# Attention phase: x chunks double-buffered across x_in and x_norm, normalised in place, with row statistics, scales and normalisation moved to earlier steps

A Trainium2 kernel in raw Bass, reviewed for correctness before it was run.

## The reference

~~~python
import numpy as np
import jax
import jax.numpy as jnp
def _softmax(x, axis=-1):
    return jax.nn.softmax(x, axis=axis)
def _gelu(x):
    return jax.nn.gelu(x, approximate=True)
def _silu(x):
    return jax.nn.silu(x)
def _sigmoid(x):
    return jax.nn.sigmoid(x)
def _layernorm(x, axis=-1, eps=1e-05):
    m = jnp.mean(x, axis=axis, keepdims=True)
    v = jnp.var(x, axis=axis, keepdims=True)
    return (x - m) / jnp.sqrt(v + eps)
def _scatter_add(tgt, idx, src, axis=0):
    return tgt.at[idx].add(src)
def _segment_sum(src, seg, n):
    return jax.ops.segment_sum(src, seg, n)
kernel_name = 'mk_flamingo_gated_d1_seqx_r2_f6197a'
def setup_inputs(seed: int=0):
    np.random.seed(seed)
    _w = jnp.asarray
    def _rec_inputs():
        import jax
        import jax.numpy as jnp
        _rk = jax.random.key(seed)
        x = -0.0005207 + 1.001 * jax.random.normal(jax.random.fold_in(_rk, 1), (2, 2048, 512), jnp.float32)
        _lenS = 2048 - jax.random.randint(jax.random.fold_in(_rk, 7), (2,), 0, max(1, 2048 // 4) + 1, jnp.int32)
        _lenS2 = 128 - jax.random.randint(jax.random.fold_in(_rk, 8), (2,), 0, max(1, 128 // 4) + 1, jnp.int32)
        _ctx_1024P = jax.random.normal(jax.random.fold_in(_rk, 11), (2, 16, 512), jnp.float32)
        _ctx_1024c = jax.random.dirichlet(jax.random.fold_in(_rk, 511), 0.3 * jnp.ones((16,), jnp.float32), (2, 128))
        _ctx_1024t = jnp.einsum('bsk,bkd->bsd', _ctx_1024c, _ctx_1024P)
        _ctx_1024t = _ctx_1024t * jax.lax.rsqrt(jnp.mean(jnp.square(_ctx_1024t)) + 1e-12) * 0.953939
        ctx_1024 = -1.52775e-05 + 0.999936 * (_ctx_1024t + 0.3 * jax.random.normal(jax.random.fold_in(_rk, 611), (2, 128, 512), jnp.float32))
        _validS = jnp.arange(2048)[None, :] < _lenS[:, None]
        _validS2 = jnp.arange(128)[None, :] < _lenS2[:, None]
        _causal = jnp.tril(jnp.ones((2048, 2048), dtype=bool))
        mask_BxS2_ik0 = jnp.where(jnp.broadcast_to(_validS2[:, :], (2, 128)), 0, 1).astype(jnp.int32)
        _g = jax.random.normal(jax.random.fold_in(_rk, 9001), (2, 1), jnp.float32)
        _g = jnp.sign(_g) * jnp.maximum(jnp.abs(_g), 1.0) + (_g == 0) * 1.0
        g_xattn = _g[0]
        g_ffn = _g[1]
        return (x, ctx_1024, mask_BxS2_ik0, g_xattn, g_ffn)
    x, ctx_1024, mask_BxS2_ik0, g_xattn, g_ffn = _rec_inputs()
    def _L0_xattn_setup():
        import jax, jax.numpy as jnp
        import numpy as np
        DIM = 512
        HEADS = 16
        HEAD_DIM = DIM // HEADS
        SCALE = HEAD_DIM ** (-0.5)
        MASK_FILL = -1000000000.0
        def layer_norm(x, gamma, beta, eps=1e-05):
            mu = jnp.mean(x, axis=-1, keepdims=True)
            var = jnp.var(x, axis=-1, keepdims=True)
            return (x - mu) * jax.lax.rsqrt(var + eps) * gamma + beta
        key = jax.random.key(seed)
        ks = jax.random.split(key, 10)
        B, N1, N2, C = (8, 128, 2048, DIM)
        s = C ** (-0.5)
        return {'x': jax.random.normal(ks[0], (B, N1, C), jnp.float32), 'kv': jax.random.normal(ks[1], (B, N2, C), jnp.float32), 'padding_mask': jax.random.randint(ks[2], (B, N2), 0, 2, jnp.int32), 'w_q': jax.random.normal(ks[3], (C, C), jnp.float32) * s, 'w_kv': jax.random.normal(ks[4], (C, 2 * C), jnp.float32) * s, 'w_proj': jax.random.normal(ks[5], (C, C), jnp.float32) * s, 'b_proj': jnp.zeros((C,), jnp.float32), 'g_x': jnp.ones((C,), jnp.float32), 'b_x': jnp.zeros((C,), jnp.float32), 'g_kv': jnp.ones((C,), jnp.float32), 'b_kv': jnp.zeros((C,), jnp.float32)}
    _L0_xattn_all = _L0_xattn_setup()
    _L0_xattn_in = {k: v for k, v in _L0_xattn_all.items() if k in ('w_q', 'w_kv', 'w_proj', 'b_proj', 'g_x', 'b_x', 'g_kv', 'b_kv')}
    del _L0_xattn_all
    def _L0_ffn_setup():
        import jax, jax.numpy as jnp
        import numpy as np
        B, S, H, F, G = (8, 1024, 512, 2048, 128)
        EPS = 1e-05
        def _dequant(q, scales, g):
            K, N = q.shape
            w = (q.astype(jnp.float32) - 128.0).reshape(K // g, g, N) * scales[:, None, :]
            return w.reshape(K, N)
        key = jax.random.key(seed)
        ks = jax.random.split(key, 8)
        x = jax.random.normal(ks[0], (B, S, H), dtype=jnp.float32)
        ln_gamma = jnp.ones((H,), jnp.float32)
        ln_beta = jnp.zeros((H,), jnp.float32)
        fc1_q = jax.random.randint(ks[1], (H, F), 0, 128, dtype=jnp.int32)
        fc2_q = jax.random.randint(ks[2], (F, H), 0, 128, dtype=jnp.int32)
        fc1_scales = jax.random.uniform(ks[3], (H // G, F), jnp.float32) * 0.02 + 0.001
        fc2_scales = jax.random.uniform(ks[4], (F // G, H), jnp.float32) * 0.02 + 0.001
        fc1_bias = jax.random.normal(ks[5], (F,), jnp.float32) * 0.02
        fc2_bias = jax.random.normal(ks[6], (H,), jnp.float32) * 0.02
        return {'x': x, 'ln_gamma': ln_gamma, 'ln_beta': ln_beta, 'fc1_q': fc1_q, 'fc1_scales': fc1_scales, 'fc1_bias': fc1_bias, 'fc2_q': fc2_q, 'fc2_scales': fc2_scales, 'fc2_bias': fc2_bias}
    _L0_ffn_all = _L0_ffn_setup()
    _L0_ffn_in = {k: v for k, v in _L0_ffn_all.items() if k in ('ln_gamma', 'ln_beta', 'fc1_q', 'fc1_scales', 'fc1_bias', 'fc2_q', 'fc2_scales', 'fc2_bias')}
    del _L0_ffn_all
    return {'x': x, 'ctx_1024': ctx_1024, 'mask_BxS2_ik0': mask_BxS2_ik0, 'g_xattn': g_xattn, 'g_ffn': g_ffn, 'L0_xattn_w_q': _L0_xattn_in['w_q'], 'L0_xattn_w_kv': _L0_xattn_in['w_kv'], 'L0_xattn_w_proj': _L0_xattn_in['w_proj'], 'L0_xattn_b_proj': _L0_xattn_in['b_proj'], 'L0_xattn_g_x': _L0_xattn_in['g_x'], 'L0_xattn_b_x': _L0_xattn_in['b_x'], 'L0_xattn_g_kv': _L0_xattn_in['g_kv'], 'L0_xattn_b_kv': _L0_xattn_in['b_kv'], 'L0_ffn_ln_gamma': _L0_ffn_in['ln_gamma'], 'L0_ffn_ln_beta': _L0_ffn_in['ln_beta'], 'L0_ffn_fc1_q': _L0_ffn_in['fc1_q'], 'L0_ffn_fc1_scales': _L0_ffn_in['fc1_scales'], 'L0_ffn_fc1_bias': _L0_ffn_in['fc1_bias'], 'L0_ffn_fc2_q': _L0_ffn_in['fc2_q'], 'L0_ffn_fc2_scales': _L0_ffn_in['fc2_scales'], 'L0_ffn_fc2_bias': _L0_ffn_in['fc2_bias']}
def reference(x, ctx_1024, mask_BxS2_ik0, g_xattn, g_ffn, L0_xattn_w_q, L0_xattn_w_kv, L0_xattn_w_proj, L0_xattn_b_proj, L0_xattn_g_x, L0_xattn_b_x, L0_xattn_g_kv, L0_xattn_b_kv, L0_ffn_ln_gamma, L0_ffn_ln_beta, L0_ffn_fc1_q, L0_ffn_fc1_scales, L0_ffn_fc1_bias, L0_ffn_fc2_q, L0_ffn_fc2_scales, L0_ffn_fc2_bias):
    import jax
    import jax.numpy as jnp
    def _L0_xattn_ref(x, kv, padding_mask, w_q, w_kv, w_proj, b_proj, g_x, b_x, g_kv, b_kv):
        import jax, jax.numpy as jnp
        import numpy as np
        DIM = 512
        HEADS = 16
        HEAD_DIM = DIM // HEADS
        SCALE = HEAD_DIM ** (-0.5)
        MASK_FILL = -1000000000.0
        def layer_norm(x, gamma, beta, eps=1e-05):
            mu = jnp.mean(x, axis=-1, keepdims=True)
            var = jnp.var(x, axis=-1, keepdims=True)
            return (x - mu) * jax.lax.rsqrt(var + eps) * gamma + beta
        B, N1, C = x.shape
        N2 = kv.shape[1]
        xn = layer_norm(x, g_x, b_x)
        kvn = layer_norm(kv, g_kv, b_kv)
        q = (xn @ w_q).reshape(B, N1, HEADS, HEAD_DIM).transpose(0, 2, 1, 3)
        kv_proj = (kvn @ w_kv).reshape(B, N2, 2, HEADS, HEAD_DIM).transpose(2, 0, 3, 1, 4)
        k, v = (kv_proj[0], kv_proj[1])
        attn = jnp.einsum('bhqd,bhkd->bhqk', q, k) * SCALE
        mask = padding_mask[:, None, None, :]
        attn = jnp.where(mask == 0, MASK_FILL, attn)
        attn = jax.nn.softmax(attn, axis=-1)
        out = jnp.einsum('bhqk,bhkd->bhqd', attn, v)
        out = out.transpose(0, 2, 1, 3).reshape(B, N1, C)
        return out @ w_proj + b_proj
    def _L0_ffn_ref(x, ln_gamma, ln_beta, fc1_q, fc1_scales, fc1_bias, fc2_q, fc2_scales, fc2_bias):
        import jax, jax.numpy as jnp
        import numpy as np
        B, S, H, F, G = (8, 1024, 512, 2048, 128)
        EPS = 1e-05
        def _dequant(q, scales, g):
            K, N = q.shape
            w = (q.astype(jnp.float32) - 128.0).reshape(K // g, g, N) * scales[:, None, :]
            return w.reshape(K, N)
        residual = x
        mu = jnp.mean(x, axis=-1, keepdims=True)
        var = jnp.mean(jnp.square(x - mu), axis=-1, keepdims=True)
        h = (x - mu) * jax.lax.rsqrt(var + EPS) * ln_gamma + ln_beta
        hf = h.reshape(-1, H)
        w1 = _dequant(fc1_q, fc1_scales, G)
        y = hf @ w1 + fc1_bias
        y = jax.nn.silu(y)
        w2 = _dequant(fc2_q, fc2_scales, G)
        z = y @ w2 + fc2_bias
        return residual + 0.5 * z.reshape(residual.shape)
    x = x + jnp.tanh(g_xattn[0]) * _L0_xattn_ref(_layernorm(x, axis=-1), ctx_1024, mask_BxS2_ik0, L0_xattn_w_q, L0_xattn_w_kv, L0_xattn_w_proj, L0_xattn_b_proj, L0_xattn_g_x, L0_xattn_b_x, L0_xattn_g_kv, L0_xattn_b_kv)
    x = x + jnp.tanh(g_ffn[0]) * _L0_ffn_ref(_layernorm(x, axis=-1), L0_ffn_ln_gamma, L0_ffn_ln_beta, L0_ffn_fc1_q, L0_ffn_fc1_scales, L0_ffn_fc1_bias, L0_ffn_fc2_q, L0_ffn_fc2_scales, L0_ffn_fc2_bias)
    return x
_drawn_inputs = setup_inputs
def setup_inputs(seed=0):
    import zlib
    import numpy as np
    out = dict(_drawn_inputs(seed))
    spreads = {'L0_xattn_b_proj': (0.0, 0.8),
     'L0_xattn_g_x': (1.0, 0.6),
     'L0_xattn_b_x': (0.0, 2.0),
     'L0_xattn_g_kv': (1.0, 0.6),
     'L0_xattn_b_kv': (0.0, 0.8),
     'L0_ffn_ln_gamma': (1.0, 0.2),
     'L0_ffn_ln_beta': (0.0, 0.1)}
    factors = {'L0_ffn_fc1_bias': 64.0, 'L0_ffn_fc2_bias': 64.0}
    for name, (base, spread) in spreads.items():
        noise = np.random.default_rng([zlib.crc32(name.encode()), seed]).standard_normal(out[name].shape)
        drawn = base * np.exp(spread * noise) if base else spread * noise
        out[name] = jnp.asarray(drawn.astype(out[name].dtype))
    for name, factor in factors.items():
        out[name] = (out[name] * factor).astype(out[name].dtype)
    return out
~~~

## The kernel before

This version passed the check below.

Parts that the change does not touch are left out, as marked.

~~~python
from contextlib import ExitStack
import numpy as np
import concourse.bass as bass
from concourse import mybir
F32 = mybir.dt.float32
F32R = mybir.dt.float32r
F16 = mybir.dt.float16
BF16 = mybir.dt.bfloat16
I32 = mybir.dt.int32
ALU = mybir.AluOpType
ACT = mybir.ActivationFunctionType
AX = mybir.AxisListType
P = 128
HEAD = 32
HG = P // HEAD
CHUNK = 512
EPS = 1e-5
FILL = -1e9
V_RANGE = 16384.0
def after(eng, semaphore, count):
    if not isinstance(count, int) or count > 0:
        eng.wait_ge(semaphore, count)
def build(nc, x, ctx, mask, g_xattn, g_ffn, w_q, w_kv, w_proj, b_proj, g_x, b_x, g_kv, b_kv,
          ln_gamma, ln_beta, fc1_q, fc1_scales, fc1_bias, fc2_q, fc2_scales, fc2_bias, out):
    B, S, D = x.shape
    KEYS = ctx.shape[1]
    F = fc1_q.shape[1]
    KB = D // P
    FB = F // P
    TT = CHUNK // P
    NCHUNK = B * S // CHUNK
    SCALE = HEAD ** -0.5
# ... lines 33 to 36 left out
    x1_dram = nc.dram_tensor("x1_dram", (B, S, D), F32, kind="Internal").ap()
    q_dram = [nc.dram_tensor(f"q_dram{n}", (2, P, CHUNK), F32, kind="Internal").ap() for n in range(2)]
# ... lines 39 to 42 left out
    with ExitStack() as whole:
        def sb(name, shape, dt, scope=whole):
            return scope.enter_context(nc.sbuf_tensor(name, shape, dt))
# ... lines 46 to 66 left out
        GROUP = 4
        w1_loaded, w2_loaded = ([whole.enter_context(nc.semaphore(f"w{w}_loaded{n}")) for n in range(FB // GROUP)]
                                for w in (1, 2))
        x1_stored = [whole.enter_context(nc.semaphore(f"x1_stored{n}")) for n in range(2)]
        with ExitStack() as raw:
            s1_raw, q1_raw, s2_raw, q2_raw = (
                raw.enter_context(nc.sbuf_tensor(name, shape, dt)) for name, shape, dt in (
# ... lines 74 to 91 left out
        w_ready, w_hi_ready, w1_ready, w2_ready = (
            whole.enter_context(nc.semaphore(n)) for n in ("w_ready", "w_hi_ready", "w1_ready", "w2_ready"))
# ... lines 94 to 146 left out
def split_product(nc, out, stationary, moving, blocks=None):
    n = len(stationary)
    for k in blocks or range(n):
        (s_hi, s_lo), (m_hi, m_lo) = stationary[k], moving[k]
        nc.tensor.matmul(out, s_hi, m_hi, start=(k == 0), stop=False)
        nc.tensor.matmul(out, s_hi, m_lo, start=False, stop=False)
        last = nc.tensor.matmul(out, s_lo, m_hi, start=False, stop=(k == n - 1))
    return last
def attention(nc, env):
    g = env.get
    eps, pause, pool_pause, x1_stored = g("eps"), g("pause"), g("pool_pause"), g("x1_stored")
    (wq_hi, wq_lo, wp_hi, wp_lo, k_hi, k_pack, v_parts, fill_col, scale16, bp_rows, max_row, ident, expo,
     gx_c, bx_c, gkv_c, bkv_c, x_chunks, x_tiles, x1_tiles, ctx, mask, cols, gates, half_gate, b2_rows) = (g(n) for n in (
         "wq_hi", "wq_lo", "wp_hi", "wp_lo", "k_hi", "k_pack", "v_parts", "fill_col", "scale16", "bp_rows",
         "max_row", "ident", "expo", "gx_c", "bx_c", "gkv_c", "bkv_c", "x_chunks", "x_tiles", "x1_tiles", "ctx", "mask",
         "cols", "gates", "half_gate", "b2_rows"))
    B, D, KB, FB, TT, KEYS, NCHUNK, SCALE = (g(n) for n in ("B", "D", "KB", "FB", "TT", "KEYS", "NCHUNK", "SCALE"))
    maxima, q_dram, all_ones = g("maxima"), g("q_dram"), g("all_ones")
    (x_in, x_norm, xt_f, xt_hi, xt_lo, stats, mean_var, ln_a, ln_r1, ln_b, ln_c, ln_r2, ln_s2, ln_r, u_scale, lng_c, lnb_c,
     x1_chunks) = (g(n) for n in ("x_in", "x_norm", "xt_f", "xt_hi", "xt_lo", "stats", "mean_var", "ln_a", "ln_r1", "ln_b",
                                  "ln_c", "ln_r2", "ln_s2", "ln_r", "u_scale", "lng_c", "lnb_c", "x1_chunks"))
    vectors = [g(n) for n in ("g_x", "b_x", "g_kv", "b_kv", "ln_gamma", "ln_beta", "fc1_bias")]
    NV = 6 * KB + FB
    UNITS = NCHUNK * KB
    PER = 2 * KB
    LOOPS = UNITS // PER
    AHEAD = KB + 2
    FIRST, LAST = -2 * KB, UNITS + 6
    PACK = 3 * HEAD + 1
    with ExitStack() as scope:
        def sb(name, shape, dt):
            return scope.enter_context(nc.sbuf_tensor(name, shape, dt))
        def sem(name):
            return scope.enter_context(nc.semaphore(name))
# ... lines 181 to 183 left out
        with ExitStack() as early:
            def tmp(name, shape, dt):
                return early.enter_context(nc.sbuf_tensor(name, shape, dt))
# ... lines 187 to 213 left out
        def psum(name):
            return scope.enter_context(nc.psum_tensor(name, [P, 512], F32))
# ... lines 216 to 218 left out
        ps_qm = psum("ps_qm")
        ps_xp = psum("ps_xp")
        ps_ctx, ps_cols = ps_max, ps_o
        ps_k, ps_v = [ps_s[0], ps_s[1], ps_den, ps_max[0]], [ps_o, ps_den]
        (vec_loaded, ctx_loaded, mask_loaded, gate_loaded, wk_loaded, wv_loaded, wq_loaded, wp_loaded, bias_loaded, ident_ready,
         pool_step, dve_step, vec_t, cols_ready, tanh_ready, ctx_stats, ctx_rstd, ctx_normed, ctx_turned, ctx_t_ready,
         k_done, k_taken, minus_ones, v_done, wq_hi_ready, wq_lo_ready, wp_hi_ready, wp_lo_ready, bias_scaled,
         fill_ready, k_top_ready, k_rest_ready, k_hi_loaded, k_pack_loaded, v_first, v_bounded, v_summed, v_scaled, v_ready,
         wp_scaled, setup_over) = (sem(n) for n in (
             "vec_loaded", "ctx_loaded", "mask_loaded", "gate_loaded", "wk_loaded", "wv_loaded", "wq_loaded", "wp_loaded",
             "bias_loaded", "ident_ready", "pool_step", "dve_step", "vec_t", "cols_ready", "tanh_ready", "ctx_stats",
             "ctx_rstd", "ctx_normed", "ctx_turned", "ctx_t_ready", "k_done", "k_taken", "minus_ones", "v_done",
             "wq_hi_ready", "wq_lo_ready", "wp_hi_ready", "wp_lo_ready", "bias_scaled", "fill_ready", "k_top_ready",
             "k_rest_ready", "k_hi_loaded", "k_pack_loaded", "v_first", "v_bounded", "v_summed", "v_scaled", "v_ready", "wp_scaled",
             "setup_over"))
        x_loaded = sem("x_loaded")
        res_loaded = [sem("res_loaded0"), sem("res_loaded1")]
        last_res_loaded = [sem(f"last_res_loaded{n}") for n in range(2)]
        q_stored, q_packed, max_packed = ([sem(f"{name}{n}") for n in range(2)] for name in ("q_stored", "q_packed", "max_packed"))
        (stats_some, stats_ready, ln_step, rstd_ready, norm_ready, xt_turned, xt_f_ready, xt_hi_ready, xt_lo_ready,
         q_done, q_hi_ready, q_lo_ready, max_done, max_taken, max_turned, max_row_ready, s_done,
         p_f_ready, p_hi_ready, p_lo_dve, p_lo_pool, pv_done, den_turned, den_inv_t, den_inv, o_f_ready, o_hi_ready, o_lo_ready,
         proj_done, x1_ready, res_biased) = (sem(n) for n in (
             "stats_some", "stats_ready", "ln_step", "rstd_ready", "norm_ready", "xt_turned", "xt_f_ready",
             "xt_hi_ready", "xt_lo_ready", "q_done", "q_hi_ready", "q_lo_ready", "max_done",
             "max_taken", "max_turned", "max_row_ready", "s_done", "p_f_ready", "p_hi_ready", "p_lo_dve",
             "p_lo_pool", "pv_done", "den_turned", "den_inv_t", "den_inv", "o_f_ready", "o_hi_ready", "o_lo_ready", "proj_done", "x1_ready",
             "res_biased"))
        def real(i, k, n):
            return not isinstance(i, int) or 0 <= PER * i + k < n
        def before_in_slot(i, k):
            return PER // 2 * i + k // 2
        def head_rows(j):
            return slice(HEAD * j, HEAD * (j + 1))
        def every_step(eng, step, setup):
            for k in range(FIRST, PER):
                if k in setup:
                    setup[k]()
                step(0, k)
            with eng.Fori(1, LOOPS - 1) as i:
                for k in range(PER):
                    step(i, k)
            for k in range(LAST - PER * (LOOPS - 1)):
                step(LOOPS - 1, k)
        def load_vectors(eng, which):
            for n in which:
                v, at = vectors[n], n * KB
                eng.dma_start(vec_rows[at:at + v.shape[0] // P, :], v.rearrange("(n p) -> n p", p=P)).then_inc(vec_loaded, 16)
        def in_tail(i, k):
            return isinstance(i, int) and PER * i + k >= UNITS - 3
        def lo_counts(i, k):
            v = PER * i + k
            more = max(0, v + 1 - (UNITS - 3)) if isinstance(i, int) else 0
            return HG // 2 * (v + 1 + more), HG // 2 * (v + 1 - more)
        def lo_taken(i, k, j):
            v = PER * i + k
            if in_tail(i, k):
                return p_lo_dve, lo_counts(i, k - 1)[0] + j + 1
            return p_lo_dve if j < HG // 2 else p_lo_pool, HG // 2 * v + j % (HG // 2) + 1
        def last_pair(i, k):
            return isinstance(i, int) and PER * i + k >= UNITS - 2
        def residual(i, k):
            return xt_f[k % 2][:, :] if last_pair(i, k) else x_res[k % 2][:, :]
        def proj_bank(i, k):
            return ps_qm if not real(i, k + KB, UNITS) and k % 2 else ps_xp
        block = scope.enter_context(nc.Block())
        @block.sync
        def _(sp):
            def load_x(i, c):
                if real(i, KB * c, UNITS + KB):
                    n = 2 * i + c
                    source = x_chunks[c % 2, i + c // 2, :, :, :] if real(i, KB * c, UNITS) else x1_chunks[0, 0, :, :, :]
                    if not real(i, KB * c, UNITS):
                        for stored in x1_stored:
                            sp.wait_ge(stored, 16 * TT // 2)
                    sp.lower_val(source.offset * 4)
                    after(sp, norm_ready, TT * n)
                    sp.dma_start(x_in[:, :, :], source).then_inc(x_loaded, 16)
            def step(i, k):
                if real(i, k + 1, UNITS):
                    pack_queries(i, k + 1)
                if k == FIRST:
                    load_x(i, 0)
                if k % KB == 2:
                    load_x(i, k // KB + 3)
                tile = k - 4
                if isinstance(i, int) and PER * i + tile == 0:
                    sp.wait_ge(wq_lo_ready, 2)
                    sp.wait_ge(wp_lo_ready, 2)
                if real(i, k, UNITS) and PER * i + k == UNITS - 2:
                    sp.wait_ge(xt_lo_ready, UNITS + KB)
                    for n in range(2):
                        sp.dma_start(xt_f[n][:, :], x_tiles[(NCHUNK - 1) % 2, (NCHUNK - 1) // 2, KB - 2 + n, :, :]
                                     ).then_inc(last_res_loaded[n], 16)
                if real(i, tile, UNITS) and not last_pair(i, tile):
                    c, t = tile // KB, tile % KB
                    source = x_tiles[c % 2, i + c // 2, t, :, :]
                    sp.lower_val(source.offset * 4)
                    after(sp, x1_ready, PER * i + tile - 1)
                    sp.dma_start(x_res[t % 2][:, :], source).then_inc(res_loaded[t % 2], 16)
                tile = k - 6
                if real(i, tile, UNITS):
# ... lines 321 to 374 left out
            setup = {-8: load_context, -7: load_weights, -3: pack_keys}
            for k in range(FIRST, LAST):
                if k in setup:
                    setup[k]()
                step(0, k)
        @block.tensor
        def _(pe):
            def queries(i, k, blocks):
# ... lines 383 to 390 left out
                if KB - 1 in blocks:
                    last.then_inc(q_done, 1)
            def scores_for_max(i, k, tiles):
                v, b, m = PER * i + k, (k // KB) % 2, k % KB
                after(pe, q_hi_ready, v + 1)
                for t in tiles:
                    after(pe, max_taken, TT * v + t - 1)
                    if t == 1:
                        after(pe, max_row_ready, v)
                    nc.tensor.matmul(ps_max[t % 2][:, :], q_hi[k % 2][:, t * P:(t + 1) * P],
                                     k_hi[:, m, b, :, :].rearrange("p j n -> p (j n)"),
                                     start=True, stop=True).then_inc(max_done, 1)
            def turn_maxima(i, k):
                v = PER * i + k
                after(pe, max_taken, TT * (v + 1))
                for t in range(TT):
                    last = nc.tensor.transpose(ps_max[1][0:HG, t * P:(t + 1) * P], maxima[k % 2][:, t, :], ident[:, :])
                last.then_inc(max_turned, 1)
            def scores(i, k, j):
# ... lines 410 to 413 left out
                after(pe, p_hi_ready, HG * v + j - 1)
                nc.tensor.matmul(ps_s[j % 2][:, :], k_pack[0:PACK, j, m, b * KEYS:(b + 1) * KEYS], q_pack[k % 2][0:PACK, j, :],
                                 start=True, stop=True).then_inc(s_done, 1)
            def weighted_values(i, k):
# ... lines 418 to 423 left out
                for n, (part, probs) in enumerate(terms):
                    for j in range(HG):
                        h = HG * m + j
                        nc.tensor.matmul(ps_o[HEAD * j:HEAD * (j + 1), :], part[:, b, h * HEAD:(h + 1) * HEAD], probs[j][:, :],
                                         start=(n == 0), stop=(n == len(terms) - 1))
                for n, probs in enumerate((p_hi, p_lo)):
                    for j in range(HG):
                        last = nc.tensor.matmul(ps_den[HEAD * j:HEAD * (j + 1), :], scale16[:, :], probs[j][:, :],
                                                start=(n == 0), stop=(n == 1))
                last.then_inc(pv_done, 1)
            def turn_x(i, k):
                job, n = PER * i + k, k % KB
                after(pe, norm_ready, TT * (2 * i + k // KB + 1))
                after(pe, xt_f_ready, job)
                after(pe, x1_ready, job - AHEAD - 5)
                for t in range(TT):
                    last = nc.tensor.transpose(ps_xp[:, t * P:(t + 1) * P], x_norm[:, t, n * P:(n + 1) * P], ident[:, :])
                last.then_inc(xt_turned, 1)
            def project(i, k, blocks):
                tile, c, t = PER * i + k, (k // KB) % 2, k % KB
                chunk = 2 * i + k // KB
                after(pe, o_hi_ready, KB * chunk + max(blocks) + 1)
                after(pe, o_lo_ready, KB * chunk + max(blocks) + 1)
                if 0 in blocks:
                    after(pe, x1_ready, tile if real(i, k + KB - 1, UNITS) else tile - 1)
                    turned = tile + 5 + AHEAD + 1
                    after(pe, xt_f_ready, min(turned, UNITS + KB) if isinstance(i, int) else turned)
                tokens = slice(t * P, (t + 1) * P)
                last = split_product(nc, proj_bank(i, k)[:, :], [(o_hi[c][:, n, tokens], o_lo[c][:, n, tokens]) for n in range(KB)],
                                     [(wp_hi[:, n, :], wp_lo[:, n, :]) for n in range(KB)], blocks)
                if KB - 1 in blocks:
                    last.then_inc(proj_done, 1)
            def step(i, k):
# ... lines 457 to 471 left out
                if real(i, k, UNITS):
                    scores(i, k, 0)
                    scores(i, k, 1)
                if real(i, k - 5, UNITS) and not real(i, k - 5 + KB, UNITS):
                    if k % 2:
                        for blocks in (first, second):
# ... lines 478 to 488 left out
            def turn_context():
                pe.wait_ge(ident_ready, 1)
                pe.wait_ge(vec_loaded, 16 * len(vectors))
                nc.tensor.transpose(ps_cols[:, 0:NV], vec_rows[:, :], ident[0:NV, 0:NV]).then_inc(vec_t, 1)
                pe.wait_ge(ctx_normed, 1)
                for k in range(KB):
                    if k >= 2:
                        pe.wait_ge(ctx_t_ready, k - 1)
                    for b in range(B):
                        last = nc.tensor.transpose(ps_ctx[k % 2][:, b * KEYS:(b + 1) * KEYS], ctx_sb[:, b, k * P:(k + 1) * P],
                                                   ident[:, :])
                    last.then_inc(ctx_turned, 1)
                pe.wait_ge(ctx_t_ready, KB)
            def keys(m):
                pe.wait_ge(wk_loaded, 16)
                for k in range(KB):
                    last = nc.tensor.matmul(ps_k[m][:, 0:B * KEYS], wkv[:, k, m * P:(m + 1) * P], ctx_t[:, k, :],
                                            start=(k == 0), stop=(k == KB - 1))
                last.then_inc(k_done, 1)
# ... lines 508 to 510 left out
            def values():
                pe.wait_ge(wv_loaded, 16)
                pe.wait_ge(cols_ready, 1)
                for b in range(B):
                    if b == 1:
                        pe.wait_ge(k_taken, 3)
                    for k in range(KB):
                        last = nc.tensor.matmul(ps_v[b][:, :], ctx_t[:, k, b * KEYS:(b + 1) * KEYS], wkv[:, k, D:2 * D],
                                                start=(k == 0), stop=(k == KB - 1))
                    last.then_inc(v_done, 1)
# ... lines 521 to 523 left out
            def first_scores():
                pe.wait_ge(v_bounded, 1)
                nc.tensor.matmul(ps_s[0][:, 0:1], all_ones[:, 0:P], v_bound[:, :], start=True, stop=True).then_inc(v_summed, 1)
                pe.wait_ge(v_scaled, 1)
                pe.wait_ge(k_pack_loaded, 16 * 3 * HG)
# ... lines 529 to 538 left out
        def _(act):
# ... lines 540 to 544 left out
            def probabilities(i, k, j):
                v, b = PER * i + k, (k // KB) % 2
                if isinstance(i, int) and v == 0 and j == 0:
                    act.wait_ge(fill_ready, 1)
                    act.wait_ge(setup_over, 2)
# ... lines 550 to 575 left out
            def step(i, k):
# ... lines 577 to 585 left out
                if real(i, k - 1, UNITS):
                    outputs_hi(i, k - 1)
                if isinstance(i, int):
                    last_steps(PER * i + k)
            def small_loads():
# ... lines 591 to 634 left out
        def _(dve):
            def take_max(i, k, tiles):
                v = PER * i + k
                after(dve, max_turned, v - 1)
                for t in tiles:
                    after(dve, max_done, TT * v + t + 1)
                    nc.vector.reduce_max(maxima[k % 2][:, t, :], ps_max[t % 2][:, :].rearrange("p (j n) -> p j n", j=HG),
# ... lines 642 to 663 left out
                nc.vector.tensor_tensor(o_f[k % 2][:, :], ps_o[:, :], inv_den[:, :], ALU.mult).then_inc(o_f_ready, 1)
            def probabilities_lo(i, k, j):
                v = PER * i + k
                if isinstance(i, int) and v == 0 and j == 0:
                    dve.wait_ge(setup_over, 2)
                after(dve, p_f_ready, HG * v + j + 1)
                after(dve, p_hi_ready, HG * v + j + 1)
                nc.vector.tensor_tensor(p_lo[j][:, :], p_f[j][:, :], p_hi[j][:, :], ALU.subtract).then_inc(p_lo_dve, 1)
            def add_residual(i, k):
                tile = PER * i + k
                after(dve, proj_done, tile + 1)
                after(dve, res_biased, tile + 1)
                if real(i, k - 2, UNITS):
                    after(dve, x1_stored[k % 2], 8 * (tile - k % 2))
                nc.vector.tensor_tensor(x1_out[k % 2][:, :], proj_bank(i, k)[:, :], residual(i, k), ALU.add).then_inc(x1_ready, 1)
            def row_stats(i, c):
                if not real(i, KB * c, UNITS + KB):
                    return
                chunk = 2 * i + c
                after(dve, x_loaded, 16 * (chunk + 1))
                for t in range(TT):
                    nc.vector.bn_stats(stats[:, t, :], x_in[:, t, :]).then_inc(stats_some, 1)
                after(dve, rstd_ready, chunk)
                after(dve, stats_some, TT * (chunk + 1))
                nc.vector.memset(pause[:, :], 0.0)
                for t in range(TT):
                    last = nc.vector.bn_aggr(mean_var[:, t, :], stats[:, t, :])
                last.then_inc(stats_ready, 1)
            def normalise_rows(i, c):
                if not real(i, KB * c, UNITS + KB):
                    return
                chunk = 2 * i + c
                after(dve, rstd_ready, chunk + 1)
                after(dve, stats_ready, chunk + 1)
                after(dve, xt_turned, KB * chunk)
                for t in range(TT):
                    nc.vector.tensor_scalar(x_norm[:, t, :], x_in[:, t, :], mean_var[:, t, 0:1], ln_r[:, t:t + 1],
                                            ALU.subtract, ALU.mult).then_inc(norm_ready, 1)
            def step(i, k):
                if real(i, k + 1, UNITS):
                    take_max(i, k + 1, (0, 1))
                if real(i, k - 6, UNITS):
                    add_residual(i, k - 6)
                if real(i, k + 1, UNITS):
                    take_max(i, k + 1, (2, 3))
                if real(i, k + 2, UNITS):
                    queries_lo(i, k + 2)
                if k % KB == 0 and k != -KB:
                    row_stats(i, k // KB + 2)
                if k % KB == 1:
                    normalise_rows(i, k // KB + 2)
                if real(i, k - 1, UNITS):
                    invert_sums(i, k - 1)
                if real(i, k, UNITS):
                    probabilities_lo(i, k, 0)
                    probabilities_lo(i, k, 1)
                if real(i, k - 1, UNITS):
                    normalise(i, k - 1)
                if real(i, k, UNITS) and in_tail(i, k):
                    probabilities_lo(i, k, 2)
                    probabilities_lo(i, k, 3)
                if isinstance(i, int):
                    last_steps(PER * i + k)
            done = [0]
            def link(ins):
                done[0] += 1
                ins.then_inc(dve_step, 1)
                dve.wait_ge(dve_step, done[0])
            def context_rows():
                nc.vector.memset(k_hi[:, :, :, :, :].bitcast(F32), 0.0)
                dve.wait_ge(ctx_loaded, 16)
                for b in range(B):
                    last = nc.vector.bn_stats(ctx_bn[:, b, :], ctx_sb[:, b, :])
                link(last)
                for b in range(B):
# ... lines 739 to 757 left out
            def key_parts():
                dve.wait_ge(wq_hi_ready, 1)
                half = slice(0, KB // 2)
                nc.vector.tensor_tensor(wq_lo[:, half, :], wq_raw[:, half, :], wq_hi[:, half, :].bitcast(F32),
                                        ALU.subtract).then_inc(wq_lo_ready, 1)
                for m in range(KB):
# ... lines 764 to 801 left out
            def last_steps(u):
                if u in (UNITS + 1, UNITS + 3):
                    dve.wait_ge(proj_done, UNITS - KB)
                    g("weights")(dve, 0, (u - UNITS) // 2)
            every_step(dve, step, {-8: context_rows, -7: masks, -4: lambda: [key_parts(), row_stats(0, 1), key_means()], -1: value_bound, 0: value_parts})
        @block.gpsimd
        def _(pool):
            def bias_residual(i, k):
                tile = PER * i + k
                if last_pair(i, k):
                    pool.wait_ge(last_res_loaded[k % 2], 16)
                else:
                    after(pool, res_loaded[k % 2], 8 * (tile - k % 2) + 16)
                nc.gpsimd.tensor_tensor(residual(i, k), residual(i, k), bp_rows[:, :], ALU.add).then_inc(res_biased, 1)
# ... lines 816 to 828 left out
            def probabilities_lo(i, k, j):
                v = PER * i + k
                if isinstance(i, int) and v == 0 and j == 2:
                    pool.wait_ge(setup_over, 2)
                after(pool, p_f_ready, HG * v + j + 1)
                after(pool, p_hi_ready, HG * v + j + 1)
                nc.gpsimd.tensor_tensor(p_lo[j][:, :], p_f[j][:, :], p_hi[j][:, :], ALU.subtract).then_inc(p_lo_pool, 1)
            def row_scales(i, c):
                if not real(i, KB * c, UNITS + KB):
                    return
                chunk = 2 * i + c
                after(pool, stats_ready, chunk + 1)
                after(pool, norm_ready, TT * chunk)
                var = mean_var[:, :, 1]
                nc.gpsimd.tensor_tensor(ln_a[:, :], var, eps[:, :], ALU.add).then_inc(ln_step, 1)
                after(pool, ln_step, 6 * chunk + 1)
# ... lines 845 to 850 left out
                nc.gpsimd.tensor_tensor(ln_a[:, :], ln_c[:, :], eps[:, :], ALU.add).then_inc(ln_step, 1)
                after(pool, ln_step, 6 * chunk + 5)
                nc.gpsimd.tensor_tensor(ln_r2[:, :], ln_a[:, :], expo[:, 0, :], ALU.pow).then_inc(ln_step, 1)
                after(pool, ln_step, 6 * chunk + 6)
                nc.gpsimd.tensor_tensor(ln_r[:, :], ln_r1[:, :], ln_r2[:, :], ALU.mult).then_inc(rstd_ready, 1)
                if not real(i, KB * c, UNITS):
                    pool.wait_ge(tanh_ready, 2)
                    nc.gpsimd.tensor_tensor(ln_s2[:, :], ln_a[:, :], expo[:, 1, :], ALU.pow).then_inc(ln_step, 1)
                    after(pool, ln_step, 6 * chunk + 7)
                    nc.gpsimd.tensor_tensor(u_scale[:, :], ln_s2[:, :], gates[:, 1:2].to_broadcast([P, TT]), ALU.mult)
            def step(i, k):
                if real(i, k + AHEAD, UNITS + KB):
                    x_lo(i, k + AHEAD)
                if real(i, k - 5, UNITS):
                    bias_residual(i, k - 5)
                if k % KB == 0 and k != -KB:
                    row_scales(i, k // KB + 2)
                if real(i, k, UNITS) and not in_tail(i, k):
                    probabilities_lo(i, k, 2)
                    probabilities_lo(i, k, 3)
                if real(i, k - 1, UNITS):
                    outputs_lo(i, k - 1)
            done = [0]
            def link(ins):
                done[0] += 1
                ins.then_inc(pool_step, 1)
                pool.wait_ge(pool_step, done[0])
            def constants():
                link(nc.gpsimd.memset(ident[:, :], 0.0))
                nc.gpsimd.affine_select(out=ident[:, :], in_=ident[:, :], compare_op=ALU.not_equal, fill=1.0, base=0,
                                        pattern=[[-1, P]], channel_multiplier=1).then_inc(ident_ready, 1)
                nc.gpsimd.memset(all_ones[:, :], 1.0)
                nc.gpsimd.memset(expo[:, 1, :], 0.5)
                nc.gpsimd.memset(eps[:, :], EPS)
                link(nc.gpsimd.memset(expo[:, 0, :], -0.5))
                nc.gpsimd.memset(k_pack[3 * HEAD:PACK, :, :, :].bitcast(F32), -1.0).then_inc(minus_ones, 1)
                pool.wait_ge(minus_ones, 1)
                pool.wait_ge(ctx_stats, 1)
# ... lines 889 to 895 left out
            def second_scales():
                row_scales(0, 1)
            def projection_weights_lo(blocks):
                pool.wait_ge(wp_hi_ready, 1)
# ... lines 900 to 909 left out
def feed_forward(nc, env):
    g = env.get
    eps, pause, act_pause = g("eps"), g("pause"), g("act_pause")
    (gates, half_gate, expo, b2_rows, ident, lng_c, lnb_c, b1_c, x1_chunks, out_chunks, fc2_q, fc2_scales, s1_raw, q1_raw,
     s2_raw, q2_raw, load_w1, load_w2, w1_loaded, w2_loaded) = (g(n) for n in (
         "gates", "half_gate", "expo", "b2_rows", "ident", "lng_c", "lnb_c", "b1_c", "x1_chunks", "out_chunks",
         "fc2_q", "fc2_scales", "s1_raw", "q1_raw", "s2_raw", "q2_raw", "load_w1", "load_w2", "w1_loaded", "w2_loaded"))
    x1_norm, ht_f, ht_hi, ht_lo = (g(n) for n in ("x_norm", "xt_f", "xt_hi", "xt_lo"))
    (w1_hi, w1_lo, w2_hi, w2_lo, y_f, y_hi, y_lo, w_steps, weights, weights_hi, w1_ready, w2_ready) = (g(n) for n in (
        "w1_hi", "w1_lo", "w2_hi", "w2_lo", "y_f", "y_hi", "y_lo", "w_steps", "weights", "weights_hi", "w1_ready",
        "w2_ready"))
    x1 = [g("x_in"), g("x1_1")]
    stats, mean_var, ln_a, ln_r1, ln_b, ln_c, ln_r2, ln_s2, ln_r, u_scale = (
        g(n) for n in ("stats", "mean_var", "ln_a", "ln_r1", "ln_b", "ln_c", "ln_r2", "ln_s2", "ln_r", "u_scale"))
    D, KB, FB, TT, NCHUNK, GROUP = (g(n) for n in ("D", "KB", "FB", "TT", "NCHUNK", "GROUP"))
    LAG = 2
    PER = 2 * FB
    STEPS = NCHUNK * FB
    LOOPS = STEPS // PER
    with ExitStack() as scope:
        def sem(name):
            return scope.enter_context(nc.semaphore(name))
        def psum(name):
            return scope.enter_context(nc.psum_tensor(name, [P, 512], F32))
        ps_y = [psum("ps_y0"), psum("ps_y1")]
        ps_h = [psum("ps_h0"), psum("ps_h1")]
        ps_z = [psum(f"ps_z{t}") for t in range(TT)]
        x1_loaded = [sem("x1_loaded0"), sem("x1_loaded1")]
        out_stored, last_stored = [sem("out_stored0"), sem("out_stored1")], sem("last_stored")
        (stats_some, stats_ready, ln_step, scales_ready, norm_ready, sum_ready, base_ready, h_turned, h_f_ready,
         h_hi_ready, h_lo_ready, y_done, y_f_ready, y_hi_ready, y_lo_ready, z_done, z_used, out_ready) = (
            sem(n) for n in ("f_stats_some", "f_stats_ready", "f_ln_step", "f_scales_ready", "f_norm_ready",
                             "sum_ready", "base_ready", "h_turned", "h_f_ready", "h_hi_ready", "h_lo_ready", "y_done",
                             "y_f_ready", "y_hi_ready", "y_lo_ready", "z_done", "z_used", "out_ready"))
# ... lines 944 to 951 left out
        def real(i, k):
            return not isinstance(i, int) or 0 <= PER * i + k < STEPS
        LOAD, STATS, SCALES, NORM, TURN, BASE = 3, 6, 7, 8, 10, 14
        EVACUATE = LAG
        block = scope.enter_context(nc.Block())
        @block.sync
        def _(sp):
            def step(i, k):
                c, f = k // FB, k % FB
                if isinstance(i, int) and i == 0 and k in (-2, LOAD + 1):
                    half = FB // GROUP // 2
                    for n in range(half) if k == -2 else range(half, 2 * half):
                        if n > 0:
                            load_w1(sp, n)
                            load_w2(sp, n)
                if f == LOAD and real(i, FB * (c + 1)):
                    chunk = 2 * i + c + 1
                    if isinstance(i, int) and i == 0 and c == 0:
                        for stored in g("x1_stored"):
                            sp.wait_ge(stored, 16 * TT * NCHUNK // 2)
                    source = x1_chunks[(c + 1) % 2, i + (c + 1) // 2, :, :, :]
                    sp.lower_val(source.offset * 4)
                    after(sp, out_stored[(c + 1) % 2], 16 * (i + (c + 1) // 2))
                    sp.dma_start(x1[(c + 1) % 2][:, :, :], source)\
                        .then_inc(x1_loaded[(c + 1) % 2], 16)
                if f == EVACUATE and real(i, FB * (c - 1)):
                    chunk = 2 * i + c - 1
                    if not real(i, FB * c):
                        for t in range(TT):
                            sp.wait_ge(out_ready, TT * chunk + t + 1)
# ... lines 982 to 1061 left out
        def _(dve):
# ... lines 1063 to 1091 left out
            def step(i, k):
# ... lines 1093 to 1102 left out
                if f == STATS:
                    after(dve, x1_loaded[b], 16 * (i + (c + 1) // 2 + b))
                    after(dve, stats_ready, chunk - 1)
                    for t in range(TT):
                        nc.vector.bn_stats(stats[:, t, :], x1[b][:, t, :]).then_inc(stats_some, 1)
                    after(dve, scales_ready, chunk - 1)
                    after(dve, stats_some, TT * chunk)
# ... lines 1110 to 1113 left out
                if f == NORM:
# ... lines 1115 to 1117 left out
                    for t in range(TT):
                        nc.vector.tensor_scalar(x1_norm[:, t, :], x1[b][:, t, :], mean_var[:, t, 0:1], ln_r[:, t:t + 1],
                                                ALU.subtract, ALU.mult).then_inc(norm_ready, 1)
                if TURN <= f < TURN + KB:
                    split_h(i, c + 1, f - TURN)
# ... lines 1123 to 1129 left out
        def _(pool):
            def step(i, k):
# ... lines 1132 to 1135 left out
                if f == SCALES:
# ... lines 1137 to 1154 left out
                    nc.gpsimd.tensor_tensor(u_scale[:, :], ln_s2[:, :], gates[:, 1:2].to_broadcast([P, TT]), ALU.mult)
                    nc.gpsimd.tensor_tensor(ln_r[:, :], ln_r1[:, :], ln_r2[:, :], ALU.mult).then_inc(scales_ready, 1)
                if f == BASE:
                    for t in range(TT):
# ... lines 1159 to 1161 left out
_INS = ['x', 'ctx_1024', 'mask_BxS2_ik0', 'g_xattn', 'g_ffn', 'L0_xattn_w_q', 'L0_xattn_w_kv', 'L0_xattn_w_proj',
# ... lines 1163 to 1165 left out
def kernel(**inputs):
# ... lines 1167 to 1170 left out
    for name in _INS:
        a = np.ascontiguousarray(inputs[name])
        arrays[f"in_{name}"] = a
        args.append(nc.dram_tensor(f"in_{name}", a.shape, mybir.dt.from_np(a.dtype), kind="ExternalInput").ap())
    out = nc.dram_tensor("out", arrays["in_x"].shape, F32, kind="ExternalOutput").ap()
# ... lines 1176 to 1179 left out
~~~

## The change

The change lets the load of the next x chunk overlap with the normalising and transposing of the current one. Even chunks are loaded into `x_in` and odd chunks into `x_norm`, and each is normalised in place, with one load semaphore per buffer. Row statistics and row scales move one step earlier, to `k % KB == 3`. The vector work is cut into halves and single tiles around `queries_lo`. The first feed-forward chunk still goes to `x_in` raw and is normalised into `x_norm`, as the second phase expects.

~~~diff
--- before.py
+++ after.py
@@ -230,9 +230,9 @@
              "ctx_rstd", "ctx_normed", "ctx_turned", "ctx_t_ready", "k_done", "k_taken", "minus_ones", "v_done",
              "wq_hi_ready", "wq_lo_ready", "wp_hi_ready", "wp_lo_ready", "bias_scaled", "fill_ready", "k_top_ready",
              "k_rest_ready", "k_hi_loaded", "k_pack_loaded", "v_first", "v_bounded", "v_summed", "v_scaled", "v_ready", "wp_scaled",
              "setup_over"))
-        x_loaded = sem("x_loaded")
+        x_loaded = [sem("x_loaded0"), sem("x_loaded1")]
         res_loaded = [sem("res_loaded0"), sem("res_loaded1")]
         last_res_loaded = [sem(f"last_res_loaded{n}") for n in range(2)]
         q_stored, q_packed, max_packed = ([sem(f"{name}{n}") for n in range(2)] for name in ("q_stored", "q_packed", "max_packed"))
         (stats_some, stats_ready, ln_step, rstd_ready, norm_ready, xt_turned, xt_f_ready, xt_hi_ready, xt_lo_ready,
@@ -263,8 +263,12 @@
         def load_vectors(eng, which):
             for n in which:
                 v, at = vectors[n], n * KB
                 eng.dma_start(vec_rows[at:at + v.shape[0] // P, :], v.rearrange("(n p) -> n p", p=P)).then_inc(vec_loaded, 16)
+        def x_rows(c):
+            return x_in if c % 2 == 0 else x_norm
+        def normal_rows(i, c):
+            return x_rows(c) if real(i, KB * c, UNITS) else x_norm
         def in_tail(i, k):
             return isinstance(i, int) and PER * i + k >= UNITS - 3
         def lo_counts(i, k):
             v = PER * i + k
@@ -291,10 +295,10 @@
                     if not real(i, KB * c, UNITS):
                         for stored in x1_stored:
                             sp.wait_ge(stored, 16 * TT // 2)
                     sp.lower_val(source.offset * 4)
-                    after(sp, norm_ready, TT * n)
-                    sp.dma_start(x_in[:, :, :], source).then_inc(x_loaded, 16)
+                    after(sp, xt_turned, KB * (n - 1))
+                    sp.dma_start(x_rows(c)[:, :, :], source).then_inc(x_loaded[c % 2], 16)
             def step(i, k):
                 if real(i, k + 1, UNITS):
                     pack_queries(i, k + 1)
                 if k == FIRST:
@@ -436,9 +440,10 @@
                 after(pe, norm_ready, TT * (2 * i + k // KB + 1))
                 after(pe, xt_f_ready, job)
                 after(pe, x1_ready, job - AHEAD - 5)
                 for t in range(TT):
-                    last = nc.tensor.transpose(ps_xp[:, t * P:(t + 1) * P], x_norm[:, t, n * P:(n + 1) * P], ident[:, :])
+                    last = nc.tensor.transpose(ps_xp[:, t * P:(t + 1) * P], normal_rows(i, k // KB)[:, t, n * P:(n + 1) * P],
+                                               ident[:, :])
                 last.then_inc(xt_turned, 1)
             def project(i, k, blocks):
                 tile, c, t = PER * i + k, (k // KB) % 2, k % KB
                 chunk = 2 * i + k // KB
@@ -675,44 +680,56 @@
                 after(dve, res_biased, tile + 1)
                 if real(i, k - 2, UNITS):
                     after(dve, x1_stored[k % 2], 8 * (tile - k % 2))
                 nc.vector.tensor_tensor(x1_out[k % 2][:, :], proj_bank(i, k)[:, :], residual(i, k), ALU.add).then_inc(x1_ready, 1)
-            def row_stats(i, c):
+            def row_stats(i, c, tiles=range(TT)):
                 if not real(i, KB * c, UNITS + KB):
                     return
                 chunk = 2 * i + c
-                after(dve, x_loaded, 16 * (chunk + 1))
-                for t in range(TT):
-                    nc.vector.bn_stats(stats[:, t, :], x_in[:, t, :]).then_inc(stats_some, 1)
+                after(dve, x_loaded[c % 2], 16 * (i + c // 2 + 1))
+                for t in tiles:
+                    nc.vector.bn_stats(stats[:, t, :], x_rows(c)[:, t, :]).then_inc(stats_some, 1)
+                if TT - 1 not in tiles:
+                    return
                 after(dve, rstd_ready, chunk)
                 after(dve, stats_some, TT * (chunk + 1))
                 nc.vector.memset(pause[:, :], 0.0)
                 for t in range(TT):
                     last = nc.vector.bn_aggr(mean_var[:, t, :], stats[:, t, :])
                 last.then_inc(stats_ready, 1)
-            def normalise_rows(i, c):
-                if not real(i, KB * c, UNITS + KB):
-                    return
+            def normalise_rows(i, c, tiles=range(TT)):
                 chunk = 2 * i + c
                 after(dve, rstd_ready, chunk + 1)
                 after(dve, stats_ready, chunk + 1)
-                after(dve, xt_turned, KB * chunk)
-                for t in range(TT):
-                    nc.vector.tensor_scalar(x_norm[:, t, :], x_in[:, t, :], mean_var[:, t, 0:1], ln_r[:, t:t + 1],
+                if not real(i, KB * c, UNITS):
+                    dve.wait_ge(xt_turned, UNITS)
+                for t in tiles:
+                    nc.vector.tensor_scalar(normal_rows(i, c)[:, t, :], x_rows(c)[:, t, :], mean_var[:, t, 0:1], ln_r[:, t:t + 1],
                                             ALU.subtract, ALU.mult).then_inc(norm_ready, 1)
+            def rows_in_step(i, k, half):
+                c = k // KB + 2
+                spread = not isinstance(i, int) or 2 * i + c >= 2 and real(i, KB * c, UNITS)
+                if k % KB == 3 and (not isinstance(i, int) or 2 * i + c + 1 >= 2):
+                    row_stats(i, c + 1, range(TT // 2 * half, TT // 2 * (half + 1)))
+                if k % KB == 0 and spread and half == 1:
+                    normalise_rows(i, c, range(TT // 2))
+                if k % KB == 1 and spread:
+                    normalise_rows(i, c, range(TT // 2 + half, TT // 2 + half + 1))
+                if k % KB == 1 and not spread and real(i, KB * c, UNITS + KB) and half == 1:
+                    normalise_rows(i, c)
             def step(i, k):
                 if real(i, k + 1, UNITS):
                     take_max(i, k + 1, (0, 1))
                 if real(i, k - 6, UNITS):
                     add_residual(i, k - 6)
                 if real(i, k + 1, UNITS):
                     take_max(i, k + 1, (2, 3))
+                if k == FIRST:
+                    row_stats(i, 0)
+                rows_in_step(i, k, 0)
                 if real(i, k + 2, UNITS):
                     queries_lo(i, k + 2)
-                if k % KB == 0 and k != -KB:
-                    row_stats(i, k // KB + 2)
-                if k % KB == 1:
-                    normalise_rows(i, k // KB + 2)
+                rows_in_step(i, k, 1)
                 if real(i, k - 1, UNITS):
                     invert_sums(i, k - 1)
                 if real(i, k, UNITS):
                     probabilities_lo(i, k, 0)
@@ -862,15 +879,17 @@
                 if real(i, k + AHEAD, UNITS + KB):
                     x_lo(i, k + AHEAD)
                 if real(i, k - 5, UNITS):
                     bias_residual(i, k - 5)
-                if k % KB == 0 and k != -KB:
-                    row_scales(i, k // KB + 2)
+                if k == FIRST:
+                    row_scales(i, 0)
                 if real(i, k, UNITS) and not in_tail(i, k):
                     probabilities_lo(i, k, 2)
                     probabilities_lo(i, k, 3)
                 if real(i, k - 1, UNITS):
                     outputs_lo(i, k - 1)
+                if k % KB == 3 and (not isinstance(i, int) or 2 * i + k // KB + 3 >= 2):
+                    row_scales(i, k // KB + 3)
             done = [0]
             def link(ins):
                 done[0] += 1
                 ins.then_inc(pool_step, 1)
~~~

## The check

The check is the build for the chip, then a run in the instruction-level simulator with its race detector on. The run must end, and the outputs must be finite and agree with the reference within bounds. The ways it can end:

A. it passes
B. a data race: two accesses to the same memory (SBUF, PSUM or DRAM) that nothing orders, a PSUM bank conflict among them
C. a semaphore race: a wait that different increments can meet, or an increment or clear that is not ordered with a wait and can change what the wait sees
D. deadlock or hang: instructions wait on each other for ever, whether the build finds the cycle, the simulator stops, or the run times out
E. NaN or inf turns up in an output or on the way
F. wrong values: finite, but they differ from the reference by more than the check allows
G. a read of memory that was never written or still holds another tile's data, or an access out of bounds
H. the build refuses the kernel: no space, an operand or instruction that the hardware rules do not allow, or a check of the builder such as low-precision accumulation
I. the chip stops the program with an error

## The review, before the run

Numbers: KB = TT = 4, UNITS = 32, PER = 8, LOOPS = 4, AHEAD = 6. `every_step` unrolls i = 0, runs i = 1, 2 in `Fori` with a symbolic i, then unrolls i = 3. SP is fully unrolled with i = 0. Chunks 0..7 are x. Chunk 8 is the first chunk of x1.

**Buffers.**
- The load of chunk n waits `after(sp, xt_turned, KB * (n - 1))`, so chunk n-2 has been transposed out of the same buffer. Chunk 8 waits for 28, and chunk 6 has left `x_in`. Safe.
- Chunk 8 is normalised into `x_norm`, which holds chunk 7. `dve.wait_ge(xt_turned, UNITS)` covers it. The old code waited for the same count at the same place in step 25.
- `turn_x` meets chunk 8 only at i = 3, where `normal_rows` sees an int and returns `x_norm`. Safe.
- In-place `tensor_scalar` uses identical input and output patterns, and `stats_ready` orders it behind `bn_stats`. Safe.
- `mean_var` is rewritten by `bn_aggr` after the previous normalise. The `stats_some` wait covers later instructions of the same engine. Safe if completion is in order.

**Semaphores.**
- `x_loaded[c % 2]` is awaited at `16 * (i + c // 2 + 1)`. Chunk 8 at i = 2, c = 4 needs 80, and five even loads give 80. Odd chunks also match.
- Two loads on one semaphore are separated through normalise, transpose and `xt_turned`.
- `stats_some` and `norm_ready` still get four increments per chunk.

**Deadlock.**
- Chunk m+3 is loaded at SP step 4m+2 and needs transpose job 4m+7, done at PE step 4m+1. DVE needs the load at step 4m+3.
- Pool runs `row_scales` at the end of step 4m+3, and DVE needs the scales in step 4m+4. No cycle found.
- Prologue: chunks 0 and 1 keep their old places. Chunk 2 has statistics at -1, normalise at 0 and 1, and its first transpose at 2. Good.

**Least trusted: chunk 8 in `row_scales`.** Its tail is guarded by `if not real(i, KB * c, UNITS):`. Only there are `ln_s2` and `u_scale` written in this phase. `real` returns True for every non-int i.

The old call was `row_scales(i, k // KB + 2)` at `k % KB == 0`. It reached chunk 8 at i = 3, k = 0, where i is an int, so the tail was emitted.

The new call is `row_scales(i, k // KB + 3)` at `k % KB == 3`. It reaches chunk 2·2 + 4 = 8 at i = 2, k = 7, inside `Fori`. The guard is then false while the body is built, so no `u_scale` write exists. The next candidate, i = 3, k = 3, is chunk 9 and returns at once. `ln_r` is still right, so the normalised rows and the transposes look healthy.

The consumer is the feed-forward phase, which takes `u_scale` from the shared environment. There `BASE` is 14 and steps start at k = -2. (-2) % 16 = 14, so the base of chunk 0 is formed before `SCALES` (f = 7) first writes `u_scale` for chunk 1. The base needs gate·sqrt(second variance + eps) to recover the first layer norm from `x_norm`. It would therefore read an SBUF tensor that nothing has written. The simulator holds NaN there, and it would spread into the first 512 output rows.

This rests on Pool using `every_step`; its driver line is not shown. The new guard `not isinstance(i, int) or ...` in Pool's own step points that way. If Pool is fully unrolled like SP, chunk 8 comes at k = 23 with an int i and the tail survives.

The DVE counterpart also handles chunk 8 statistics inside the loop, but `row_stats` has no tail special to that chunk. Its normalise stays at i = 3.

**Other.** SBUF use is unchanged and there is one more semaphore. `x_norm` is transposed with the same `ident` as `ctx_sb`, so it should be plain fp32 and a legal target for an SP load. The arithmetic is unchanged.

A 19%, B 5%, C 2%, D 4%, E 43%, F 5%, G 20%, H 1%, I 1%.

Forecast: E.

## The result

The version read memory that it had not written, or went out of bounds.

~~~text
RuntimeError: Attempt to read data for sbuf tensor u_scale (id: 29) accessed memory that's uninitialized
~~~

## The repair

A later version passed the same check. Against the failing version:

~~~diff
--- before.py
+++ after.py
@@ -864,37 +864,39 @@
                 nc.gpsimd.tensor_tensor(ln_b[:, :], var, ln_r1[:, :], ALU.mult).then_inc(ln_step, 1)
                 after(pool, ln_step, 6 * chunk + 3)
                 nc.gpsimd.tensor_tensor(ln_c[:, :], ln_b[:, :], ln_r1[:, :], ALU.mult).then_inc(ln_step, 1)
                 after(pool, ln_step, 6 * chunk + 4)
                 nc.gpsimd.tensor_tensor(ln_a[:, :], ln_c[:, :], eps[:, :], ALU.add).then_inc(ln_step, 1)
                 after(pool, ln_step, 6 * chunk + 5)
                 nc.gpsimd.tensor_tensor(ln_r2[:, :], ln_a[:, :], expo[:, 0, :], ALU.pow).then_inc(ln_step, 1)
                 after(pool, ln_step, 6 * chunk + 6)
                 nc.gpsimd.tensor_tensor(ln_r[:, :], ln_r1[:, :], ln_r2[:, :], ALU.mult).then_inc(rstd_ready, 1)
-                if not real(i, KB * c, UNITS):
-                    pool.wait_ge(tanh_ready, 2)
-                    nc.gpsimd.tensor_tensor(ln_s2[:, :], ln_a[:, :], expo[:, 1, :], ALU.pow).then_inc(ln_step, 1)
-                    after(pool, ln_step, 6 * chunk + 7)
-                    nc.gpsimd.tensor_tensor(u_scale[:, :], ln_s2[:, :], gates[:, 1:2].to_broadcast([P, TT]), ALU.mult)
+            def sum_scales():
+                pool.wait_ge(tanh_ready, 2)
+                nc.gpsimd.tensor_tensor(ln_s2[:, :], ln_a[:, :], expo[:, 1, :], ALU.pow).then_inc(ln_step, 1)
+                pool.wait_ge(ln_step, 6 * NCHUNK + 7)
+                nc.gpsimd.tensor_tensor(u_scale[:, :], ln_s2[:, :], gates[:, 1:2].to_broadcast([P, TT]), ALU.mult)
             def step(i, k):
                 if real(i, k + AHEAD, UNITS + KB):
                     x_lo(i, k + AHEAD)
                 if real(i, k - 5, UNITS):
                     bias_residual(i, k - 5)
                 if k == FIRST:
                     row_scales(i, 0)
                 if real(i, k, UNITS) and not in_tail(i, k):
                     probabilities_lo(i, k, 2)
                     probabilities_lo(i, k, 3)
                 if real(i, k - 1, UNITS):
                     outputs_lo(i, k - 1)
                 if k % KB == 3 and (not isinstance(i, int) or 2 * i + k // KB + 3 >= 2):
                     row_scales(i, k // KB + 3)
+                if isinstance(i, int) and PER * i + k == UNITS:
+                    sum_scales()
             done = [0]
             def link(ins):
                 done[0] += 1
                 ins.then_inc(pool_step, 1)
                 pool.wait_ge(pool_step, done[0])
             def constants():
                 link(nc.gpsimd.memset(ident[:, :], 0.0))
                 nc.gpsimd.affine_select(out=ident[:, :], in_=ident[:, :], compare_op=ALU.not_equal, fill=1.0, base=0,
                                         pattern=[[-1, P]], channel_multiplier=1).then_inc(ident_ready, 1)
~~~

## Which parts matter

Each of these was run through the same check:

- only the part of the repair at lines 873 to 877 (from `if not real(i, KB * c, UNITS):`) of the failing version: read memory that it had not written, or went out of bounds, as before

## Why

**The fault.** `u_scale` has one write in the attention phase, in the tail of Pool's `row_scales`. That tail sits under `if not real(i, KB * c, UNITS):` and is meant for the ninth set of rows only, chunk 8, the first chunk of x1.

The helper is `return not isinstance(i, int) or 0 <= PER * i + k < n`. For a loop variable that is not a Python int it always returns True. Inside `with eng.Fori(1, LOOPS - 1) as i:` the guard is therefore always false when the body is built, and the tail is never emitted there.

**The arithmetic.** KB is 4, PER 8, UNITS 32 and LOOPS 4. `every_step` unrolls i = 0, loops over i = 1 and 2, and unrolls i = 3.

- Before the change the call was `row_scales(i, k // KB + 2)` at `k % KB == 0`. Chunk 8 came at i = 3, k = 0 with c = 2. There `real` computes 24 + 8 = 32, which is not below 32, so the tail was emitted.
- After the change the call is `row_scales(i, k // KB + 3)` at `k % KB == 3`. Chunk 8 comes at i = 2, k = 7 with c = 4, since 2·2 + 4 = 8. That trip is inside `Fori`, so no tail is built.
- The remaining calls do not help. Those with int i at i = 0 reach only chunks 0 to 4, where `real` is True. The first call at i = 3 is k = 3, chunk 9, and it returns at the first test, because 24 + 12 is not below UNITS + KB = 36.

So no instruction of the attention phase writes `u_scale`. Feed-forward writes it again in its `f == SCALES` branch, but the message shows that some read came before any write: `Attempt to read data for sbuf tensor u_scale (id: 29) accessed memory that's uninitialized`. The two scale instructions were absent from the program, so no wait or ordering was at issue.

**The repair.** It has two parts.

- The first lifts the tail out of `row_scales` into `sum_scales`, without the guard.
- The second adds the call under `if isinstance(i, int) and PER * i + k == UNITS:`. This is true once, at i = 3, k = 8, in the unrolled end, where k runs from 0 to 13.

The first part alone was run and failed as before: it only defines a function that nothing calls. The call is therefore needed. The call without the definition was not run; it would name a function that does not exist.

**Cure or silence.** It is a cure. `ln_a` still holds chunk 8's second variance plus eps at that point, because every later `row_scales` call of this phase returns early. The wait is unchanged in value: `6 * NCHUNK + 7` is 55, and `6 * chunk + 7` with chunk 8 was 55. Nine chunks give 54 increments of `ln_step`, and `ln_s2` gives the last one. The real scale is computed before the phase ends, and the later version passed.

**Not involved.** The repair touches nothing in the buffer swap, the split `x_loaded`, the in-place normalise or the new step placement on DVE. Moving `row_scales` one step earlier exposed the fault, and the repair keeps that move.

**Not settled.** Pool's driver line and the reading instruction are among the omitted lines. That Pool is not fully unrolled follows from the failure, since chunk 8 would then have had an int i and the tail would have been built; `every_step` is the one looping driver shown for this phase.

## On a chip

The harm would be real: the program lacks the instructions that compute `u_scale` for the first feed-forward chunk, so a chip would use whatever bytes the tensor's place in SBUF held, with no checker to object. That rests on the code; nothing shown says what those bytes would be.

## The review in hindsight

The review named the cause and chose another letter. The deciding step was counting out where chunk 8 lands: "It reaches chunk 2·2 + 4 = 8 at i = 2, k = 7, inside `Fori`", followed by "The guard is then false while the body is built, so no `u_scale` write exists." The run and the repair bear out both. It also said openly that this rested on Pool using `every_step`, whose driver line is not shown.

The step that went wrong came after that: "It would therefore read an SBUF tensor that nothing has written. The simulator holds NaN there, and it would spread into the first 512 output rows." The first sentence already describes case G. The second assumed that the read would go through and that the NaN would be caught downstream. The simulator stopped at the read itself, naming the tensor. By the review's own account the tensor had no write before its first use, and the read of never-written memory comes before any NaN that it could yield. The review gave G 20% and E 43%, so ranking these two cost it the letter.

## What to carry to other kernels

When work moves to an earlier or later step of a kernel that unrolls its ends and loops over its middle, count out the trip on which each special chunk now lands. A guard evaluated in Python, such as `isinstance(i, int)` or a helper that returns True for a loop variable, cannot pick out one trip of a hardware loop; code meant for one chunk vanishes, or is built into every trip, if that chunk moves into the loop. Then list every tensor written only under such a guard and check that a write is still built before the first read. Here the missing write showed as a refused read of that tensor; a tensor that had been written earlier could be read stale instead, without such a refusal.
